# A change to a kernel

A Trainium2 kernel in raw Bass. Each change is traced through the code before it is run; then its result is given, and at the end why.

## The inputs

From the reference program:

~~~python
kernel_name = 'mk_decoder_preln_d1_seqx_r4_4040d3'
~~~

The reference program's inputs, by name, type and shape:

~~~text
x: float32 [16, 128, 256]
ctx_1024: float32 [16, 128, 256]
L0_attn_w_q: float32 [256, 256]
L0_attn_w_k: float32 [256, 256]
L0_attn_w_v: float32 [256, 256]
L0_xattn_Wq: float32 [8, 128, 256]
L0_xattn_bq: float32 [8, 128]
L0_xattn_Wk: float32 [8, 128, 256]
L0_xattn_bk: float32 [8, 128]
L0_xattn_Wv: float32 [8, 128, 256]
L0_xattn_bv: float32 [8, 128]
L0_xattn_Wc: float32 [256, 1024]
L0_xattn_bc: float32 [256]
L0_ffn_rw1: float32 [256, 256]
L0_ffn_rb1: float32 [256]
L0_ffn_rw2: float32 [256, 8]
L0_ffn_rb2: float32 [8]
L0_ffn_ew1: float32 [8, 256, 512]
L0_ffn_eb1: float32 [8, 512]
L0_ffn_ew2: float32 [8, 512, 256]
L0_ffn_eb2: float32 [8, 256]
~~~

## The kernel

This version passes the check below. Parts that the changes do not touch are left out, as marked.

~~~python
from contextlib import ExitStack
import numpy as np
import concourse.bass as bass
from concourse import mybir
F32 = mybir.dt.float32
F16 = mybir.dt.float16
BF16 = mybir.dt.bfloat16
U32 = mybir.dt.uint32
I32 = mybir.dt.int32
ALU = mybir.AluOpType
ACT = mybir.ActivationFunctionType
AX = mybir.AxisListType.X
P = 128
B, L, D = 16, 128, 256
GB = 4
G = B // GB
TOK = GB * L
KC = D // P
H, DH = 8, 128
DILATIONS = (1, 1, 2, 2, 4, 4, 8, 8)
WIN = 64
E, HID = 8, 512
MC = HID // P
PARTS = E + E // 2
EPS = 1e-5
NEG = -1e30
UP = 256.0
DOWN = 1.0 / (UP * UP)
MID = 16.0
MID_DOWN = 1.0 / (MID * UP)
ATTN_SCALE = DOWN * DOWN / float(D) ** 0.5
ROW = 2 * D + 2 * E
def bc(ap, shape):
    return ap.to_broadcast(shape)
class Room:
    def __init__(self, ap):
        self.ap, self.at = ap, 0
    def take(self, a, b):
        view = self.ap[:, self.at:self.at + a * b].rearrange("p (a b) -> p a b", a=a)
        self.at += a * b
        assert self.at <= self.ap.shape[1]
        return view
    def cells(self, n, dt=F32):
        words = -(-n * (2 if dt is F16 else 4) // 4)
        view = self.ap[:, self.at:self.at + words]
        self.at += words
        assert self.at <= self.ap.shape[1]
        return view if dt is F32 else view.bitcast(dt)
    def grid(self, a, b, dt=F32):
        return self.cells(a * b, dt).rearrange("p (a b) -> p a b", a=a)
SLOTS = 3
STEPS = 6
LAG = 2
TILES = (B * L * 2 + E * (P - 1)) // P
TRAIL = 2 * LAG + SLOTS
OLD = B - GB
CHOOSE, NEW_COUNTS, NEW_LANES = 3, 6, 8
FULL = -(-(OLD * L * 2 - E * (P - 1)) // P)
REST = (B * L * 2 - FULL * P + E * (P - 1)) // P
assert FULL + REST == TILES
WORDS_FULL = -(-FULL // STEPS)
WORDS = WORDS_FULL - (-REST // STEPS)
JO, JN = 2 * OLD, 2 * GB
FAR = 16384
SKIP = 8192
RW = ROW // 2
CONSTS = (("before", P), ("iota_p", P), ("iota_t", TILES), ("steps", B), ("less", E * E), ("token", B), ("iota8", E),
          ("ident", P), ("octal", STEPS))
def column(t):
    return t if t < FULL else t - FULL + WORDS_FULL * STEPS
def decoder(nc, a, out):
# ... lines 72 to 75 left out
    rows = nc.dram_tensor("rows", [B * L, ROW // 2], U32, kind="Internal").ap()
    picked = nc.dram_tensor("picked", [2 * B * L, D], F32, kind="Internal").ap()
    base = nc.dram_tensor("resid", [B * L, D], F32, kind="Internal").ap()
    split = nc.dram_tensor("split", [P, PARTS, MC, 2, D], F16, kind="Internal").ap()
    with ExitStack() as ctx:
        def sb(name, shape, dt=F32):
            return ctx.enter_context(nc.sbuf_tensor(name, shape, dt))
        def bank(name):
            return ctx.enter_context(nc.psum_tensor(name, [P, 512], F32))
        def sem(name):
            return ctx.enter_context(nc.semaphore(name))
# ... lines 87 to 94 left out
        before, iota_p, iota_t, steps, less, token, iota8, ident, octal = (cols[k] for k, _ in CONSTS)
# ... lines 96 to 105 left out
        cst = sb("cst", [P, 2 * P + 5 * P])
# ... lines 107 to 160 left out
        TPA, TPB, PJ, SC, OV, OP = 7, 6, 18, (8, 6), 2, 6
        PROJ = 14
        HALVES = (slice(0, GB // 2), slice(GB // 2, GB))
# ... lines 164 to 183 left out
        kept, waited = sem("kept"), sem("waited")
# ... lines 185 to 191 left out
        up_in, split_up_in, split_in = [sem(f"up_in{i}") for i in range(2)], sem("split_up_in"), sem("split_in")
        room = Room(small)
        hot_old, hot_new = room.cells(2 * OLD * E), room.cells(2 * GB * E)
        both = room.grid(B, E, F16)
        over, mixed = room.grid(E, B), room.grid(E, E)
        place_old, place_new, rest = room.grid(OLD, E), room.grid(GB, E), room.grid(OLD, E)
        later = room.grid(OLD, E)
        slot, sloti, ti, ri = room.cells(JO + JN), room.cells(JO + JN, I32), room.cells(JO + JN, I32), room.cells(JO + JN, I32)
        tf, rf = room.cells(JO + JN, F16), room.cells(JO + JN)
        sign, signed = room.cells(B), room.cells(JO + JN)
        inv, mag, size, isneg, iszero, dsum = (room.cells(REST) for _ in range(6))
        texp, digits = room.cells(WORDS * STEPS), room.grid(WORDS, STEPS)
        packed = room.cells(WORDS)
        below = room.grid(REST, E)
        pay = room.cells((JO + JN) * REST, F16)
        (count, full_n, full_first, quota, used, used_s, first_s, open_, off_o, off_n, rest_n, rest_first, last_t, shift_o,
         shift_n, left, left_n) = (room.cells(E) for _ in range(17))
        sooner, sooner_n = room.grid(G, TILES // SLOTS), room.cells(G)
        ends, ends_old = room.cells(G), room.cells(G - 1)
        hot_r = raws[:].bitcast(F16).rearrange("p (j n) -> p j n", n=P)
        room = Room(halved[:].bitcast(F32))
        b1, b2f, b2, b2l = room.cells(E * MC), room.cells(D), room.cells(D, F16), room.cells(D, F16)
        pick = room.cells(E * P, F16)
        hot_t = room.cells((JO + JN) * REST)
        placed = room.cells(2 * B * E)
        room = Room(cst)
        got = [room.cells(RW, U32) for _ in range(SLOTS)]
        room = Room(up_f[:, E // 2:E].rearrange("p e n -> p (e n)"))
        hT = [room.grid(MC, P) for _ in range(SLOTS)]
        hTh = [room.grid(MC, P, F16) for _ in range(SLOTS)]
        hTl = [room.grid(MC, P, F16) for _ in range(SLOTS)]
        xt = [room.grid(4, P, F16) for _ in range(SLOTS)]
        room = Room(wch[:].rearrange("p h d -> p (h d)").bitcast(F32))
        ys = [room.cells(D) for _ in range(SLOTS)]
        resid = v2[:].rearrange("p b n -> p (b n)").rearrange("p (b d) -> p b d", b=B)
        z0 = up_f[:, 0:E // 2].rearrange("p e n -> p (e n)").rearrange("p (b d) -> p b d", b=B)
        z1 = outs[:].rearrange("p (b d) -> p b d", b=B)
        beforeh, onesh, iotah = (sb(n, [P, P], F16) for n in ("beforeh", "onesh", "iotah"))
        gate = [sb(f"gate{s}", [P, 1]) for s in range(STEPS)]
        src_row, dst_row = sb("src_row", [P, TILES], U32), sb("dst_row", [P, TILES], U32)
        texp_i, packed_i = sb("texp_i", [P, WORDS * STEPS], I32), sb("packed_i", [P, WORDS], I32)
        early_i, euler = sb("early_i", [P, G], I32), sb("euler", [P, GB])
        tp, hb, yb = sc0, (pj0, pj1, op), (sc1, tpA, tpB)
        USE = OV * G
        RANK_OLD, TABLE_OLD, HIDDEN, LOGITS = USE + 1, USE + 2, (USE + 3, USE + 5), USE + 7
        RANK_NEW, TABLE_NEW = USE + 8, USE + 9
        small_in, b2_hi, b2_lo, b2_lo_in = (sem(n) for n in ("small_in", "b2_hi", "b2_lo", "b2_lo_in"))
        chain, counted, hot_t_done, pay_done, lanes_done = (
            sem(n) for n in ("chain", "counted", "hot_t_done", "pay_done", "lanes_done"))
        idx_done, dst_done, texp_done, packed_done = (sem(n) for n in ("idx_done", "dst_done", "texp_done", "packed_done"))
        gathered = [sem(f"gathered{s}") for s in range(SLOTS)]
        scattered = [sem(f"scattered{s}") for s in range(SLOTS)]
        tp_full, tp_free, gated = sem("tp_full"), sem("tp_free"), sem("gated")
        h_full, silu_done, h_hi, h_lo = (sem(n) for n in ("h_full", "silu_done", "h_hi", "h_lo"))
        y_full, y_free, y_part = sem("y_full"), sem("y_free"), sem("y_part")
        z0_in, z1_in = ([sem(f"z{k}_in{g}") for g in range(G)] for k in range(2))
        early_done, out_done = sem("early_done"), sem("out_done")
        summed, fin_done, resid_in = sem("summed"), sem("fin_done"), sem("resid_in")
        picked_t = picked.rearrange("(k g p b) d -> k g p b d", k=2, b=GB, g=G)
        out_t = out.rearrange("b p d -> (b p) d").rearrange("(g p b) d -> g p b d", b=GB, g=G)
        block = ctx.enter_context(nc.Block())
        @block.sync
        def _(sp):
            sp.sem_inc(row_out, 16)
            sp.dma_start(xg[:], x_t[0]).then_inc(xg_in, 16)
            sp.dma_start(w1f, w1a).then_inc(w1_in, 16)
            sp.dma_start(dc[:], disp).then_inc(const_in, 16)
            sp.dma_start(cg[:], c_t[0]).then_inc(cg_in, 16)
            sp.dma_start(wkf, w2a[:, :, 0:1024]).then_inc(wk_in, 16)
            sp.dma_start(cst[:], consts).then_inc(table_in, 16)
            sp.dma_start(bias[:], xbias).then_inc(table_in, 16)
            sp.dma_start(wvf, w2a[:, :, 1024:2048]).then_inc(wv_in, 16)
            sp.dma_start(wqf, w2a[:, :, 2048:3072]).then_inc(wq_in, 16)
            sp.dma_start(bcs[:], bcd.rearrange("(a n) -> a n", a=1).broadcast_to([P, D])).then_inc(bc_in, 16)
            sp.dma_start(wcf, wca).then_inc(wc_in, 16)
            sp.dma_start(r1f, rw1).then_inc(r_in, 16)
            sp.dma_start(rw2s[:], rw2).then_inc(r_in, 16)
            sp.dma_start(rb1s[:], rb1).then_inc(r_in, 16)
            sp.dma_start(rb2s[:], rb2.rearrange("(a n) -> a n", a=1).broadcast_to([P, E])).then_inc(r_in, 16)
            for k in range(2):
                sp.sem_inc(halves_out[k], 16)
            sp.sem_inc(base_out, 16)
            def part(c):
                sp.dma_start(raw[c % 2][:], staged[:, c]).then_inc(raw_in[c % 2], 16)
            def keep_part(c):
                sp.wait_ge(part_lo, c + 1)
                sp.dma_start(split[:, c], halves[c % 2][:]).then_inc(halves_out[c % 2], 16)
                if c + 2 < PARTS:
                    part(c + 2)
            def context(g):
                sp.wait_ge(c_lo, g)
                sp.dma_start(cg[:], c_t[g]).then_inc(cg_in, 16)
            def tokens(g):
                sp.wait_ge(ov_free, OV * (g - 1) + 2)
                sp.wait_ge(op_free, OP * (g - 1) + 2)
                sp.dma_start(xg[:], x_t[g]).then_inc(xg_in, 16)
            part(0)
            part(1)
            context(1)
            tokens(1)
            for r in range(G - 1):
                if r + 2 < G:
                    context(r + 2)
                keep_part(4 * r)
                sp.wait_ge(base_done, r + 1)
                sp.dma_start(base_t[r], x2[:]).then_inc(base_out, 16)
                keep_part(4 * r + 1)
                keep_part(4 * r + 2)
                if r + 2 < G:
                    tokens(r + 2)
                keep_part(4 * r + 3)
                sp.wait_ge(wrow2, r + 1)
                sp.dma_start(rows_t[r], row[:].bitcast(U32)).then_inc(row_out, 16)
            sp.wait_ge(pj_full[0], PJ * (G - 1) + PROJ)
            sp.wait_ge(pj_full[1], PJ * (G - 1) + PROJ)
            for i in range(2):
                sp.dma_start(up_f[:, 2 * i:2 * i + 2, :], late[:, 2 * i:2 * i + 2, :]).then_inc(up_in[i], 16)
            for k in range(2):
                sp.wait_ge(halves_out[k], 16 * (PARTS // 2) + 16)
            sp.dma_start(up[:, 0:E // 2], split[:, E:PARTS]).then_inc(split_up_in, 16)
            sp.dma_start(b1, eb1).then_inc(small_in, 16)
            sp.dma_start(b2f, eb2).then_inc(small_in, 16)
            sp.dma_start(pick, pick_expert).then_inc(small_in, 16)
            sp.wait_ge(sc_full[0], SC[0] * (G - 1) + 5)
            sp.wait_ge(sc_full[1], SC[1] * (G - 1) + 4)
            for i in range(4):
                sp.dma_start(down[:, 2 * i:2 * i + 2], split[:, 2 * i:2 * i + 2]).then_inc(split_in, 16)
            sp.wait_ge(b2_lo, 1)
            sp.dma_start(b2[E:2 * E, :], b2l[0:E, :]).then_inc(b2_lo_in, 16)
            sp.wait_ge(wrow2, G)
            sp.dma_start(rows_t[G - 1], row[:].bitcast(U32)).then_inc(row_out, 16)
            sp.wait_ge(base_done, G + 1)
            sp.dma_start(base_t[G - 1], x2[:]).then_inc(base_out, 16)
            sp.wait_ge(base_out, 16 * G + 16)
            sp.dma_start(resid.rearrange("p (g b) d -> p g b d", b=GB),
                         base.rearrange("(g p b) d -> p g b d", b=GB, g=G)).then_inc(resid_in, 16)
            sp.wait_ge(early_done, 1)
            def scattered_for(k):
                n = sp.value_load(early_i[0:1, k:k + 1], min_val=16, max_val=16 * (TILES // SLOTS))
                for s in range(SLOTS):
                    sp.wait_ge(scattered[s], n)
            scattered_for(0)
            for g in range(G):
                sp.dma_start(z0[:, g * GB:(g + 1) * GB], picked_t[0, g]).then_inc(z0_in[g], 16)
            for g in range(G - 1):
                scattered_for(g + 1)
                sp.dma_start(z1[:, g * GB:(g + 1) * GB], picked_t[1, g]).then_inc(z1_in[g], 16)
            for g in range(G - 1):
                sp.wait_ge(fin_done, g + 1)
                sp.dma_start(out_t[g], z0[:, g * GB:(g + 1) * GB]).then_inc(out_done, 16)
            sp.wait_ge(out_done, 16 * G)
        @block.gpsimd
        def _(pool):
            pool.memset(still[:], 0.0).then_inc(still_set, 1)
            pool.memset(nhalf[:], -0.5).then_inc(nhalf_set, 1)
            pool.memset(euler[:], 2.718281828459045).then_inc(nhalf_set, 1)
            pool.wait_ge(nhalf_set, 2)
            def power(k, n, bs=slice(0, GB)):
                pool.wait_ge(ln[k]["var"], n + 1)
                pool.tensor_tensor(rstd[:, bs], veps[:, bs], nhalf[:, bs], ALU.pow).then_inc(ln[k]["pow"], 1)
            def front(g, r=None):
                for i, dst in enumerate((qr, kr)):
                    pool.wait_ge(pj_free[0], PJ * g + i + 1)
                    pool.wait_ge(pj_free[1], PJ * g + i + 1)
                    if r is not None:
                        pool.wait_ge(max1, g)
                    pool.tensor_tensor(dst[:, 0, :], rope[:, 0, :], rope[:, 2, :], ALU.add)
                    pool.tensor_tensor(dst[:, 1, :], rope[:, 3, :], rope[:, 1, :], ALU.subtract)\
                        .then_inc(rope_add, 1)
                    if i == 0 and r is not None:
                        power(3, r)
                power(2, g)
                if r is None:
                    pool.wait_ge(bc_done, 1)
                pool.wait_ge(ln[2]["xn"], g + 1)
                pool.tensor_tensor(x1[:], x1[:], bcs[:].unsqueeze(1).to_broadcast([P, GB, D]), ALU.add)\
                    .then_inc(x1_bias, 1)
            def back(g, more):
                for n in range(8):
                    if n == 0 and more:
                        power(1, g + 1)
                    if n >= 2:
                        pool.wait_ge((tpA_full, tpB_full)[n % 2],
                                     (TPA * g + 3, TPB * g + 2)[n % 2] + (n - 2) // 2 + 1)
                    pool.wait_ge(inv2_done, 8 * g + n + 1)
                    for k in (slice(0, 2), slice(2, 4)):
                        pool.tensor_tensor(pn2[:, n % 2, k], p2[:, n % 2, k],
                                           inv2[:, n % 2, k].unsqueeze(2).to_broadcast([P, 2, P]), ALU.mult)\
                            .then_inc(norm2, 1)
            power(1, 0)
            pool.wait_ge(bc_in, 16)
            front(0)
            with pool.Fori(0, G - 1) as g:
                back(g, True)
                front(g + 1, g)
            back(G - 1, False)
            def gather(t):
                s = t % SLOTS
                if t >= SLOTS:
                    pool.wait_ge(tp_free, t - SLOTS + 1)
                    pool.wait_ge(gated, t - SLOTS + 1)
                known = B if t >= FULL else OLD
                pool.indirect_dma_start(got[s], None, rows[0:known * L],
                                        bass.IndirectOffsetOnAxis(src_row[:, t:t + 1], 0),
                                        bounds_check=known * L - 1, oob_is_err=False).then_inc(gathered[s], 16)
            def scatter(t):
                s = t % SLOTS
                if t == 0:
                    pool.wait_ge(dst_done, 1)
                if t == FULL:
                    pool.wait_ge(dst_done, 2)
                if t + LAG + 1 < TILES:
                    pool.wait_ge(h_lo, t + LAG + 1)
                pool.wait_ge(y_free, t + 2)
                pool.indirect_dma_start(picked, bass.IndirectOffsetOnAxis(dst_row[:, t:t + 1], 0), ys[s], None,
                                        bounds_check=2 * B * L - 1, oob_is_err=False).then_inc(scattered[s], 16)
            pool.wait_ge(row_out, 16 * (G - 1) + 16)
            pool.wait_ge(idx_done, 1)
            gather(0)
            gather(1)
            power(3, G - 1, HALVES[0])
            gather(2)
            power(3, G, HALVES[1])
            for t in range(SLOTS, TILES):
                if t == FULL:
                    pool.wait_ge(row_out, 16 * G + 16)
                    pool.wait_ge(idx_done, 2)
                gather(t)
                if t >= TRAIL:
                    scatter(t - TRAIL)
                if t == CHOOSE + 5:
                    pool.wait_ge(gdiff, G)
                    pool.tensor_tensor(ge[:], euler[:], gd[:], ALU.pow).then_inc(gexp, 1)
                if t == NEW_LANES + 5:
                    pool.wait_ge(hot_t_done, 1)
                    pool.tensor_tensor(pay.rearrange("p (j t) -> p j t", j=JO + JN),
                                       hot_t.rearrange("p (j t) -> p j t", j=JO + JN),
                                       signed.unsqueeze(2).to_broadcast([P, JO + JN, REST]), ALU.mult).then_inc(pay_done, 1)
            for t in range(TILES - TRAIL, TILES):
                scatter(t)
        @block.scalar
        def _(act):
            copy = lambda out, in_, scale=1.0: act.activation(out, in_, ACT.Copy, scale=scale)
            def high(k, n, dst, bs=slice(0, GB)):
                act.wait_ge(ln[k]["xn"], n + 1)
                copy(dst, xn[:, bs]).then_inc(ln[k]["hi"], 1)
            def early(g, part):
                if part == 0:
                    act.wait_ge(cg_in, 16 * (g + 1))
                    copy(cTh[:], cg[:], UP).then_inc(c_hi, 1)
                else:
                    act.wait_ge(tpA_full, TPA * (g - 1) + 3)
                    high(1, g, nh[:])
            def turned(g):
                act.wait_ge(tpA_full, TPA * g + 1)
                copy(xTh[:], tpA[:].bitcast(F16)).then_inc(tpA_free, 1)
            def project(g, kind, js):
                for j in js:
                    s = j % 2
                    if (kind, j) == (2, 4):
                        act.wait_ge(wc_lo, 1)
                    act.wait_ge(pj_full[s], PJ * g + 2 + 4 * kind + j // 2 + 1)
                    if kind == 1:
                        h0 = 512 * (j % 2)
                        copy(v2[:, j // 2, h0:h0 + 512], pj[s][:], DOWN).then_inc(pj_free[s], 1)
                    else:
                        out, b = ((kT, H + j), None, (qT, j))[kind]
                        act.activation(out[:, j, :], pj[s][:], ACT.Identity, bias=bias[:, b:b + 1],
                                       scale=DOWN).then_inc(pj_free[s], 1)
            def rows_high(r):
                act.wait_ge(row_out, 16 * r + 16)
                high(3, r, row[:, :, 0:D])
            def router(r, u0, u1):
                for m in range(KC):
                    act.wait_ge(sc_full[m], (u0, u1)[m] + 2)
                    act.activation(th[:, m, :], sc[m][:], ACT.Tanh, bias=rb1half[:, m:m + 1],
                                   scale=0.5 * DOWN).then_inc(r_tanh, 1)
            def gate_exp(r):
                act.wait_ge(gdiff, r + 1)
                act.activation(ge[:], gd[:], ACT.Exp).then_inc(gexp, 1)
            def part_high(r, k):
                c = k % 2
                act.wait_ge(raw_in[c], 32 * r + 16 * (k // 2) + 16)
                act.wait_ge(halves_out[c], 32 * r + 16 * (k // 2) + 16)
                copy(halves[c][:, :, 0, :], raw[c][:], UP).then_inc(part_hi, 1)
            def weights_high(i, q, src):
                act.wait_ge(q, 16)
                copy(w2h[:, :, 1024 * i:1024 * i + 1024], src, UP).then_inc(w2_hi, 1)
            def front(g, r=None):
                if r is not None:
                    part_high(r, 1)
                for i, (bank_, full, free, use) in enumerate(((ov, ov_full, ov_free, OV * g), (op, op_full, op_free, OP * g))):
                    act.wait_ge(full, use + 1)
                    copy(v1[:, 2 * i:2 * i + 2, :], bank_[:], DOWN).then_inc(free, 1)
                if r is None:
                    weights_high(1, wv_in, wvf)
                project(g, 0, range(2))
                if r is not None:
                    part_high(r, 2)
                    rows_high(r)
                project(g, 0, range(2, 4))
                if r is None:
                    weights_high(2, wq_in, wqf)
                act.wait_ge(neg1, g + 1)
                for b in range(GB):
                    last = act.activation(p1[:, b, :], sc0[:, b * P:(b + 1) * P], ACT.Exp,
                                          bias=nm1[:, b:b + 1], scale=ATTN_SCALE, accum_out=sum1[:, b:b + 1])
                last.then_inc(sc_free[0], 1)
                project(g, 0, range(4, 8))
                act.wait_ge(tpA_full, TPA * g + 2)
                copy(pT1[:], tpA[:]).then_inc(tpA_free, 1)
                if r is not None:
                    act.wait_ge(sc_full[0], SC[0] * r + 7)
                    copy(rTh[:], sc0[:].bitcast(F16)).then_inc(sc_free[0], 1)
                project(g, 1, range(1))
                if r is not None:
                    part_high(r, 3)
                project(g, 1, range(1, 4))
                if r is not None:
                    act.wait_ge(rope_add, 2 * g + 2)
                    router(r, SC[0] * r + 6, SC[1] * r + 4)
                else:
                    act.wait_ge(r_in, 64)
                    copy(r1h[:], r1f, UP).then_inc(r1_hi, 1)
                    copy(rb1half[:], rb1s[:], 0.5).then_inc(r1_hi, 1)
                    project(g, 1, range(4, 6))
                high(2, g, nh[:])
                project(g, 1, range(4 if r is not None else 6, 8))
                act.wait_ge(tpA_full, TPA * g + 3)
                copy(xTh[:], tpA[:].bitcast(F16)).then_inc(tpA_free, 1)
                if r is None:
                    act.wait_ge(wc_in, 16)
                    copy(wch[:], wcf, UP).then_inc(wc_hi, 1)
                else:
                    gate_exp(r)
            def up_high(i):
                act.wait_ge(up_in[i], 16)
                e = slice(E // 2 + 2 * i, E // 2 + 2 * i + 2)
                copy(up[:, e, :, 0, :].rearrange("p e m d -> p (e m) d"),
                     up_f[:, 2 * i:2 * i + 2, :].rearrange("p e (m d) -> p (e m) d", m=MC), UP).then_inc(up_hi, 1)
            def back(g, more):
                project(g, 2, range(5))
                for n in range(8 + 4):
                    if n >= 4:
                        m = n - 4
                        hh = 4 * (m % 2)
                        if m >= 4:
                            act.wait_ge(op_full, OP * g + 2 + m // 2 - 1)
                        act.wait_ge(pj_full[m % 2], PJ * g + PROJ + m // 2 + 1)
                        copy(oTh[:, (m // 2) % 2, hh:hh + 4, :].rearrange("p a b -> p (a b)"), pj[m % 2][:], MID)\
                            .then_inc(o_hi, 1)
                    if more and n == 8:
                        early(g + 1, 0)
                    if more and n == 11:
                        part_high(g, 0)
                        turned(g + 1)
                    if not more and n in (4, 6):
                        up_high((4, 6).index(n))
                    if not more and n == 8:
                        act.preload_act_table(ACT.Silu)
                    if not more and n == 10:
                        act.wait_ge(small_in, 48)
                        copy(b2, b2f, UP).then_inc(b2_hi, 1)
                    if n >= 8:
                        continue
                    s = n % 2
                    if n >= 2:
                        act.wait_ge(norm2, 16 * g + 2 * n - 2)
                    act.wait_ge(neg2, 8 * g + n + 1)
                    for i in range(4):
                        last = act.activation(p2[:, s, i, :], sc[s][:, i * P:(i + 1) * P], ACT.Exp,
                                              bias=nm2[:, s, i:i + 1], scale=1.0,
                                              accum_out=sum2[:, s, i:i + 1])
                    last.then_inc(sc_free[s], 1)
                    if more and n == 0:
                        early(g + 1, 1)
            act.wait_ge(w1_in, 16)
            copy(w1h, w1f, UP).then_inc(w1_hi, 1)
            high(1, 0, nh[:])
            act.wait_ge(cg_in, 16)
            copy(cTh[:], cg[:], UP).then_inc(c_hi, 1)
            turned(0)
            weights_high(0, wk_in, wkf)
            front(0)
            act.wait_ge(r1_hi, 2)
            with act.Fori(0, G - 1) as g:
                back(g, True)
                front(g + 1, g)
            back(G - 1, False)
            def last_high(h):
                high(3, G - 1 + h, row[:, HALVES[h], 0:D], HALVES[h])
            def last_turned(h):
                act.wait_ge(tpA_full, TPA * G + h + 1)
                t = slice(h * 2 * P, (h + 1) * 2 * P)
                copy(rTh[:, :, t], tpA[:].bitcast(F16).rearrange("p (c t) -> p c t", c=KC)[:, :, t]).then_inc(tpA_free, 1)
            def last_hidden(h):
                act.wait_ge(ov_full, HIDDEN[h] + KC - 1)
                for m in range(KC):
                    t = slice(h * 2 * P, (h + 1) * 2 * P)
                    act.activation(th[:, m, t], ov[:, m * 2 * P:(m + 1) * 2 * P], ACT.Tanh, bias=rb1half[:, m:m + 1],
                                   scale=0.5 * DOWN).then_inc(last_tanh, 1)
            def take(t):
                act.wait_ge(tp_full, t + 1)
                copy(xt[t % SLOTS][:].rearrange("p a b -> p (a b)"), tp[:].bitcast(F16)[:, 0:4 * P]).then_inc(tp_free, 1)
            def silu(t):
# ... lines 597 to 601 left out
                e = act.value_load(texp_i[0:1, bass.ds(column(t), 1)], min_val=0, max_val=E - 1)
                act.wait_ge(h_full, t + 1)
                for m in range(MC):
                    last = act.activation(hT[s][:, m, :], hb[s][:, m * P:(m + 1) * P], ACT.Silu,
# ... lines 606 to 635 left out
            def norm(k, n, src, bs=slice(0, GB)):
                for b in range(bs.start, bs.stop):
                    last = dve.bn_stats(stats[:, b, :], src[:, b, :])
                last.then_inc(ln[k]["stats"], 1)
                dve.wait_ge(ln[k]["stats"], n + 1)
                dve.sem_inc(waited, 1)
                for b in range(bs.start, bs.stop):
                    last = dve.bn_aggr(mv[:, b, :], stats[:, b, :])
                last.then_inc(ln[k]["aggr"], 1)
                dve.wait_ge(ln[k]["aggr"], n + 1)
                dve.tensor_scalar(veps[:, bs], mv[:, bs, 1], EPS, None, ALU.add).then_inc(ln[k]["var"], 1)
            def normed(k, n, src, bs=slice(0, GB)):
                dve.wait_ge(ln[k]["pow"], n + 1)
                dve.tensor_scalar(rstd_up[:, bs], rstd[:, bs], UP, None, ALU.mult).then_inc(ln[k]["rstd"], 1)
                dve.wait_ge(ln[k]["rstd"], n + 1)
                for b in range(bs.start, bs.stop):
                    last = dve.tensor_scalar(xn[:, b, :], src[:, b, :], mv[:, b, 0:1], rstd_up[:, b:b + 1],
                                             ALU.subtract, ALU.mult)
                last.then_inc(ln[k]["xn"], 1)
            def low(k, n, hi, dst, bs=slice(0, GB)):
                dve.wait_ge(ln[k]["xn"], n + 1)
                dve.wait_ge(ln[k]["hi"], n + 1)
                dve.tensor_tensor(dst, xn[:, bs], hi, ALU.subtract).then_inc(ln[k]["lo"], 1)
            def context_low(g):
                dve.wait_ge(c_hi, g + 1)
                dve.scalar_tensor_tensor(out=cTl[:], in0=cg[:], scalar=UP, in1=cTh[:], op0=ALU.mult,
                                         op1=ALU.subtract).then_inc(c_lo, 1)
            def early(g, part):
                if part == 0:
                    dve.wait_ge(xg_in, 16 * (g + 1))
                    norm(1, g, xg)
                elif part == 1:
                    normed(1, g, xg)
                elif part == 2:
                    context_low(g)
                else:
                    dve.wait_ge(tpB_full, TPB * (g - 1) + 2)
                    low(1, g, nh[:], nl[:])
            def turned(g):
                dve.wait_ge(tpB_full, TPB * g + 1)
                dve.tensor_copy(xTl[:], tpB[:].bitcast(F16)).then_inc(tpB_free, 1)
            def weights_low2(i, src):
                dve.wait_ge(w2_hi, i + 1)
                dve.scalar_tensor_tensor(out=w2l[:, :, 1024 * i:1024 * i + 1024], in0=src, scalar=UP,
                                         in1=w2h[:, :, 1024 * i:1024 * i + 1024], op0=ALU.mult,
                                         op1=ALU.subtract).then_inc(w2_lo, 1)
            def part_low(r, k):
                dve.wait_ge(part_hi, 4 * r + k + 1)
                dve.scalar_tensor_tensor(out=halves[k % 2][:, :, 1, :], in0=raw[k % 2][:], scalar=UP,
                                         in1=halves[k % 2][:, :, 0, :], op0=ALU.mult, op1=ALU.subtract).then_inc(part_lo, 1)
            def weights_low(i):
                dve.wait_ge(up_hi, i + 1)
                e = slice(E // 2 + 2 * i, E // 2 + 2 * i + 2)
                dve.scalar_tensor_tensor(out=up[:, e, :, 1, :].rearrange("p e m d -> p (e m) d"),
                                         in0=up_f[:, 2 * i:2 * i + 2, :].rearrange("p e (m d) -> p (e m) d", m=MC),
                                         scalar=UP, in1=up[:, e, :, 0, :].rearrange("p e m d -> p (e m) d"),
                                         op0=ALU.mult, op1=ALU.subtract).then_inc(up_lo, 1)
            def base_half(h):
                bs = HALVES[h]
                dve.wait_ge(ln[3]["xn"], G + h)
                dve.scalar_tensor_tensor(out=x2[:, bs], in0=xn[:, bs], scalar=1.0 / UP, in1=x2[:, bs], op0=ALU.mult,
                                         op1=ALU.add).then_inc(base_done, 1)
            def rows_low_half(h):
                bs = HALVES[h]
                low(3, G - 1 + h, row[:, bs, 0:D], row[:, bs, D:2 * D], bs)
            def last_turned(h):
                dve.wait_ge(tpB_full, TPB * G + h + 1)
                t = slice(h * 2 * P, (h + 1) * 2 * P)
                dve.tensor_copy(rTl[:, :, t], tpB[:].bitcast(F16).rearrange("p (c t) -> p c t", c=KC)[:, :, t])\
                    .then_inc(tpB_free, 1)
            def last_hidden(h):
                t = slice(h * 2 * P, (h + 1) * 2 * P)
                dve.wait_ge(last_tanh, KC * (h + 1))
                for m in range(KC):
                    dve.tensor_scalar(xb[:, m, t], ov[:, m * 2 * P:(m + 1) * 2 * P], DOWN, rb1s[:, m:m + 1],
                                      ALU.mult, ALU.add).then_inc(ov_free, 1)
                    dve.wait_ge(ov_free, HIDDEN[h] + m)
                    dve.scalar_tensor_tensor(out=xb[:, m, t], in0=th[:, m, t], scalar=1.0, in1=xb[:, m, t],
                                             op0=ALU.add, op1=ALU.mult).then_inc(last_hid, 1)
            def rows_low(r):
                normed(3, r, x2)
                dve.wait_ge(ln[3]["xn"], r + 1)
                dve.scalar_tensor_tensor(out=x2[:], in0=xn[:], scalar=1.0 / UP, in1=x2[:], op0=ALU.mult,
                                         op1=ALU.add).then_inc(base_done, 1)
                low(3, r, row[:, :, 0:D], row[:, :, D:2 * D])
            def router_turned(r, u1):
                dve.wait_ge(sc_full[1], u1 + 1)
                dve.tensor_copy(rTl[:], sc1[:].bitcast(F16)).then_inc(sc_free[1], 1)
            def router(r, u0, u1):
                for m in range(KC):
                    dve.wait_ge(r_tanh, KC * r + m + 1)
                    dve.tensor_scalar(xb[:, m, :], sc[m][:], DOWN, rb1s[:, m:m + 1], ALU.mult, ALU.add)\
                        .then_inc(sc_free[m], 1)
                    dve.wait_ge(sc_free[m], (u0, u1)[m] + 2)
                    dve.scalar_tensor_tensor(out=xb[:, m, :], in0=th[:, m, :], scalar=1.0, in1=xb[:, m, :],
                                             op0=ALU.add, op1=ALU.mult).then_inc(r_hid, 1)
# ... lines 732 to 839 left out
            def done(ins):
                step[0] += 1
                ins.then_inc(chain, 1)
            def settled():
                dve.wait_ge(chain, step[0])
# ... lines 845 to 860 left out
            def over_experts(v, n):
                return v.unsqueeze(1).to_broadcast([P, n, E])
            def prefix(dst, src):
                done(dve.tensor_tensor(mixed, over_experts(src, E), less.rearrange("p (a b) -> p a b", a=E), ALU.mult))
                settled()
                done(dve.tensor_reduce(dst, mixed, AX, ALU.add))
            def slots_of(hot_k, place, first_j, n):
                at = 2 * E * (first_j // 2)
                flat = placed[:, at:at + 2 * n * E]
                done(dve.tensor_tensor(flat.rearrange("p (k c) -> p k c", k=2), hot_k.rearrange("p (k c) -> p k c", k=2),
                                       place.rearrange("p b e -> p (b e)").unsqueeze(1).to_broadcast([P, 2, n * E]), ALU.mult))
                settled()
                done(dve.tensor_reduce(slot[:, first_j:first_j + 2 * n], flat.rearrange("p (j e) -> p j e", e=E), AX, ALU.add))
            def tile_experts(first, tiles, count_, at):
                done(dve.tensor_tensor(last_t, first, tiles, ALU.add))
                settled()
                done(dve.tensor_tensor(below[:, 0:count_, :], over_experts(last_t, count_),
                                       iota_t[:, 0:count_].unsqueeze(2).to_broadcast([P, count_, E]), ALU.is_le))
                settled()
                done(dve.tensor_reduce(texp[:, at:at + count_], below[:, 0:count_, :], AX, ALU.add))
                settled()
                done(dve.tensor_scalar(texp[:, at:at + count_], texp[:, at:at + count_], float(E - 1), None, ALU.min))
            def pack(w0, w1):
                settled()
                c = slice(w0 * STEPS, w1 * STEPS)
                dve.tensor_copy(texp_i[:, c], texp[:, c]).then_inc(texp_done, 1)
                done(dve.tensor_tensor(digits[:, w0:w1, :], texp[:, c].rearrange("p (i s) -> p i s", s=STEPS),
                                       octal.unsqueeze(1).to_broadcast([P, w1 - w0, STEPS]), ALU.mult))
                settled()
                done(dve.tensor_reduce(packed[:, w0:w1], digits[:, w0:w1, :], AX, ALU.add))
                settled()
                dve.tensor_copy(packed_i[:, w0:w1], packed[:, w0:w1]).then_inc(packed_done, 1)
            def lane_rows(j0, j1):
                dve.tensor_tensor(hot_r[:, j0:j1, :], iotah[:].unsqueeze(1).to_broadcast([P, j1 - j0, P]),
                                  rf[:, j0:j1].unsqueeze(2).to_broadcast([P, j1 - j0, P]), ALU.is_equal).then_inc(lanes_done, 1)
            def constants():
                dve.tensor_copy(beforeh[:], before)
                dve.tensor_copy(iotah[:], iota_p)
                dve.memset(onesh[:], 1.0)
                done(dve.memset(texp, 0.0))
            def old_counts():
                dve.wait_ge(ov_full, RANK_OLD)
                done(dve.tensor_copy(count, ov[:, OLD * E:(OLD + 1) * E]))
                settled()
                done(dve.scalar_tensor_tensor(out=over[:, :, 0:OLD], in0=count.unsqueeze(2).to_broadcast([P, E, OLD]),
                                              scalar=-float(P - 1), in1=steps[:, 0:OLD].unsqueeze(1).to_broadcast([P, E, OLD]),
                                              op0=ALU.add, op1=ALU.is_gt))
                settled()
                done(dve.tensor_reduce(full_n, over[:, :, 0:OLD], AX, ALU.add))
            def old_tiles():
                settled()
                prefix(full_first, full_n)
                settled()
                done(dve.tensor_scalar(quota, full_first, -1.0, float(FULL), ALU.mult, ALU.add))
                settled()
                done(dve.scalar_tensor_tensor(out=used, in0=quota, scalar=0.0, in1=full_n, op0=ALU.max, op1=ALU.min))
                dve.tensor_scalar(first_s, full_first, float(P), None, ALU.mult)
                settled()
                done(dve.tensor_scalar(used_s, used, float(P), None, ALU.mult))
# ... lines 920 to 956 left out
            def sources(use, n, at):
                dve.wait_ge(ov_full, use)
                dve.tensor_copy(inv[:, 0:n], ov[:, 0:n]).then_inc(ov_free, 1)
                dve.wait_ge(ov_free, use)
                done(dve.scalar_tensor_tensor(out=mag[:, 0:n], in0=inv[:, 0:n], scalar=-1.0, in1=inv[:, 0:n], op0=ALU.mult,
                                              op1=ALU.max))
                settled()
                dve.tensor_scalar(src_row[:, at:at + n], mag[:, 0:n], -1.0, 0.0, ALU.add, ALU.max).then_inc(idx_done, 1)
            def targets(n, at):
                dve.tensor_scalar(size[:, 0:n], mag[:, 0:n], -1.0, None, ALU.add)
                dve.tensor_scalar(isneg[:, 0:n], inv[:, 0:n], 0.0, float(B * L), ALU.is_lt, ALU.mult)
                done(dve.tensor_scalar(iszero[:, 0:n], inv[:, 0:n], 0.0, float(SKIP), ALU.is_equal, ALU.mult))
                settled()
                done(dve.tensor_tensor(dsum[:, 0:n], size[:, 0:n], isneg[:, 0:n], ALU.add))
                settled()
                dve.tensor_tensor(dst_row[:, at:at + n], dsum[:, 0:n], iszero[:, 0:n], ALU.add).then_inc(dst_done, 1)
            def new_counts():
                dve.wait_ge(ov_full, RANK_NEW)
                done(dve.tensor_tensor(left, ov[:, GB * E:(GB + 1) * E], open_, ALU.add))
                settled()
                done(dve.tensor_tensor(over, left.unsqueeze(2).to_broadcast([P, E, B]),
                                       steps.unsqueeze(1).to_broadcast([P, E, B]), ALU.is_gt))
                settled()
                done(dve.tensor_reduce(left_n, over, AX, ALU.add))
            def new_tiles():
                settled()
                prefix(rest_first, left_n)
                settled()
                done(dve.scalar_tensor_tensor(out=shift_o, in0=rest_first, scalar=float(P), in1=off_o, op0=ALU.mult, op1=ALU.add))
                settled()
                done(dve.tensor_tensor(shift_n, shift_o, rest_n, ALU.add))
            def new_places():
                settled()
                dve.tensor_tensor(place_new, ov[:, 0:GB * E].rearrange("p (b e) -> p b e", b=GB), over_experts(shift_n, GB),
                                  ALU.add).then_inc(ov_free, 1)
                done(dve.tensor_tensor(place_old, rest, over_experts(shift_o, OLD), ALU.add))
                dve.wait_ge(ov_free, RANK_NEW)
                settled()
                slots_of(hot_old, place_old, 0, OLD)
                slots_of(hot_new, place_new, JO, GB)
# ... lines 997 to 1010 left out
            def counts_of_ends():
                dve.tensor_copy(ends[:, G - 1:G], place_new[:, 0, E - 1:E])
                done(dve.tensor_scalar(ends[:, 0:G - 1], ends_old, shift_o[:, E - 1:E], -float(FAR), ALU.add, ALU.add))
                settled()
                done(dve.scalar_tensor_tensor(out=sooner, in0=iota_t.rearrange("p (n s) -> p n s", s=SLOTS)[:, :, 0].unsqueeze(1)
                                              .to_broadcast([P, G, TILES // SLOTS]), scalar=float(P),
                                              in1=ends.unsqueeze(2).to_broadcast([P, G, TILES // SLOTS]),
                                              op0=ALU.mult, op1=ALU.is_lt))
                settled()
                done(dve.tensor_reduce(sooner_n, sooner, AX, ALU.add))
                settled()
                dve.tensor_scalar(early_i[:], sooner_n, 16.0, 16.0, ALU.mult, ALU.max).then_inc(early_done, 1)
            def hidden_low(t):
                s = t % SLOTS
                dve.wait_ge(h_hi, t + 1)
                dve.scalar_tensor_tensor(out=hTl[s][:], in0=hT[s][:], scalar=MID, in1=hTh[s][:], op0=ALU.mult,
                                         op1=ALU.subtract).then_inc(h_lo, 1)
            def take(t):
                s = t % SLOTS
                if t in (0, FULL):
                    dve.wait_ge(texp_done, (0, FULL).index(t) + 1)
                e = dve.value_load(texp_i[0:1, bass.ds(column(t), 1)], min_val=0, max_val=E - 1)
                dve.wait_ge(gathered[s], 16 * (t // SLOTS + 1))
                if t >= STEPS:
                    dve.wait_ge(y_free, t - STEPS + 2)
                dve.tensor_scalar(gate[t % STEPS][:], got[s].bitcast(F32)[:, bass.ds(e + D, 1)], MID_DOWN, None,
                                  ALU.mult).then_inc(gated, 1)
            def weigh_out(t):
                s = t % SLOTS
                if t >= SLOTS:
                    dve.wait_ge(scattered[s], 16 * (t // SLOTS))
                dve.wait_ge(y_full, t + 1)
                g = gate[t % STEPS]
                dve.tensor_scalar(ys[s], yb[s][:, 0:D], g[:], None, ALU.mult).then_inc(y_part, 1)
                dve.wait_ge(y_part, t + 1)
                dve.scalar_tensor_tensor(out=ys[s], in0=yb[s][:, D:2 * D], scalar=g[:], in1=ys[s],
                                         op0=ALU.mult, op1=ALU.add).then_inc(y_free, 1)
            def back(g, more):
                def sums(n):
                    s = n % 2
                    dve.wait_ge(sc_free[s], (SC[0] * g + 1, SC[1] * g)[s] + n // 2 + 1)
                    if n >= 2:
                        dve.wait_ge(norm2, 16 * g + 2 * n - 2)
                    dve.reciprocal(inv2[:, s, :], sum2[:, s, :]).then_inc(inv2_done, 1)
                def transposed(m):
                    full, free, src = ((tpA_full, tpA_free, tpA), (tpB_full, tpB_free, tpB))[m % 2]
                    dve.wait_ge(full, ((TPA * g + 3), (TPB * g + 2))[m % 2] + m // 2 + 1)
                    if m >= 2:
                        dve.wait_ge(pj_full[m % 2], PJ * g + PROJ + m // 2)
                    dve.tensor_copy(pT2[:, m % 2].rearrange("p a b -> p (a b)"), src[:]).then_inc(free, 1)
                def outputs_low(m):
                    hh = 4 * (m % 2)
                    dve.wait_ge(o_hi, 8 * g + m + 1)
                    dve.scalar_tensor_tensor(out=oTl[:, (m // 2) % 2, hh:hh + 4, :].rearrange("p a b -> p (a b)"),
                                             in0=pj[m % 2][:], scalar=MID,
                                             in1=oTh[:, (m // 2) % 2, hh:hh + 4, :].rearrange("p a b -> p (a b)"),
                                             op0=ALU.mult, op1=ALU.subtract).then_inc(pj_free[m % 2], 1)
# ... lines 1068 to 1223 left out
        def _(pe):
            def transposes(bankA, bankB, hi, lo, fullA, fullB, lows, n):
                for dst, src, full in ((bankA, hi, fullA), (bankB, lo, fullB)):
                    if full is fullB:
                        pe.wait_ge(lows, n)
                    view = dst[:].bitcast(F16)
                    for c in range(KC):
                        for b in range(GB):
                            last = pe.transpose(view[:, c * TOK + b * P:c * TOK + (b + 1) * P],
                                                src(b, c), identh[:])
                    last.then_inc(full, 1)
            def three(out, whi, wlo, xhi, xlo):
                terms = [(c, w, v) for c in range(KC) for w, v in ((whi, xhi), (whi, xlo), (wlo, xhi))]
                for i, (c, w, v) in enumerate(terms):
                    last = pe.matmul(out, w(c), v(c), start=(i == 0), stop=(i == len(terms) - 1))
                return last
            def turn_tokens(g, after=True):
                pe.wait_ge(ln[1]["hi"], g + 1)
                if after:
                    pe.wait_ge(tpA_free, TPA * g)
                    pe.wait_ge(tpB_free, TPB * g)
                transposes(tpA, tpB, lambda b, c: nh[:, b, c * P:(c + 1) * P],
                           lambda b, c: nl[:, b, c * P:(c + 1) * P], tpA_full, tpB_full, ln[1]["lo"], g + 1)
# ... lines 1247 to 1261 left out
            def turn_rows(r, u0, u1):
                pe.wait_ge(ln[3]["hi"], r + 1)
                pe.wait_ge(sc_free[0], u0)
                pe.wait_ge(sc_free[1], u1)
                transposes(sc0, sc1, lambda b, c: row[:, b, c * P:(c + 1) * P],
                           lambda b, c: row[:, b, D + c * P:D + (c + 1) * P], sc_full[0], sc_full[1],
                           ln[3]["lo"], r + 1)
            def router_hidden(r, u0, u1):
                pe.wait_ge(r1_hi, 2)
                pe.wait_ge(r1_lo, 1)
                pe.wait_ge(sc_free[0], u0 + 1)
                pe.wait_ge(sc_free[1], u1 + 1)
                for m in range(KC):
                    three(sc[m][:], lambda c: r1h[:, c, m * P:(m + 1) * P], lambda c: r1l[:, c, m * P:(m + 1) * P],
                          lambda c: rTh[:, c, :], lambda c: rTl[:, c, :]).then_inc(sc_full[m], 1)
            def logits(r, u0):
                pe.wait_ge(r_in, 64)
                pe.wait_ge(r_hid, KC * (r + 1))
                pe.wait_ge(sc_free[0], u0 + 2)
                for b in range(GB):
                    for m in range(KC):
                        last = pe.matmul(sc0[:, b * E:(b + 1) * E], xb[:, m, b * P:(b + 1) * P], rw2s[:, m, :],
                                         start=(m == 0), stop=(m == KC - 1))
                last.then_inc(sc_full[0], 1)
# ... lines 1286 to 1355 left out
            def ranks(bs, use_counted, free):
                n_all = bs.stop - bs.start
                pe.wait_ge(counted, use_counted)
                pe.wait_ge(ov_free, free)
                pe.matmul(ov[:, 0:n_all * E], beforeh[:], both[:, bs].rearrange("p b e -> p (b e)"), start=True, stop=True,
                          skip_group_check=True)
                for b in range(n_all):
                    n = n_all - b
                    ins = pe.matmul(ov[:, (b + 1) * E:(n_all + 1) * E].rearrange("p (n e) -> p n e", n=n), onesh[:],
                                    both[:, bs.start + b:bs.start + b + 1, :].to_broadcast([P, n, E]), start=False, stop=True,
                                    skip_group_check=True)
                ins.then_inc(ov_full, 1)
            def table(entries, tiles, paid, lanes, free):
                pe.wait_ge(ov_free, free)
                pe.wait_ge(pay_done, paid)
                pe.wait_ge(lanes_done, lanes)
                for j in range(entries):
                    ins = pe.matmul(ov[:, 0:tiles], hot_r[:, j, :], pay[:, j * tiles:(j + 1) * tiles],
                                    start=(j == 0), stop=(j == entries - 1))
                ins.then_inc(ov_full, 1)
            def turn(t):
                s = t % SLOTS
                pe.wait_ge(gathered[s], 16 * (t // SLOTS + 1))
                pe.wait_ge(tp_free, t)
                g = got[s].bitcast(F16)
                v = tp[:].bitcast(F16)
                for j in range(4):
                    ins = pe.transpose(v[:, j * P:(j + 1) * P], g[:, j * P:(j + 1) * P], identh[:])
                ins.then_inc(tp_full, 1)
# ... lines 1385 to 1388 left out
                def turn_quad(m):
                    dst, full, free, use = ((tpA, tpA_full, tpA_free, TPA * g + 3),
                                            (tpB, tpB_full, tpB_free, TPB * g + 2))[m % 2]
                    pe.wait_ge(free, use + m // 2)
                    for i in range(4):
                        if i % 2 == 0:
                            pe.wait_ge(norm2, 16 * g + 2 * m + i // 2 + 1)
                        last = pe.transpose(dst[:, i * P:(i + 1) * P], pn2[:, m % 2, i, :], ident)
                    last.then_inc(full, 1)
# ... lines 1398 to 1455 left out
            def keep_warm(bank_, count):
                for _ in range(count):
                    pe.matmul(bank_[:], still[:, 0:P], still[:], start=True, stop=True, skip_group_check=True)
# ... lines 1459 to 1485 left out
            def last_hidden(h):
                t = slice(h * 2 * P, (h + 1) * 2 * P)
                pe.wait_ge(tpA_free, TPA * G + h + 1)
                pe.wait_ge(tpB_free, TPB * G + h + 1)
                pe.wait_ge(ov_free, HIDDEN[h] - 1)
                for m in range(KC):
                    three(ov[:, m * 2 * P:(m + 1) * 2 * P], lambda c: r1h[:, c, m * P:(m + 1) * P],
                          lambda c: r1l[:, c, m * P:(m + 1) * P], lambda c: rTh[:, c, t], lambda c: rTl[:, c, t])\
                        .then_inc(ov_full, 1)
            def last_logits():
                pe.wait_ge(last_hid, KC * 2)
                pe.wait_ge(ov_free, LOGITS - 1)
                for b in range(GB):
                    for m in range(KC):
                        last = pe.matmul(ov[:, b * E:(b + 1) * E], xb[:, m, b * P:(b + 1) * P], rw2s[:, m, :],
                                         start=(m == 0), stop=(m == KC - 1))
                last.then_inc(ov_full, 1)
            LOAD_AT = 4
# ... lines 1504 to 1506 left out
            def load(i):
                pe.reg_load(next_turn, packed_i[0:1, i:i + 1])
            def experts():
                w = pe.snap(next_turn, min_val=0, max_val=E ** STEPS - 1)
                return [(w >> (3 * k)) & (E - 1) for k in range(STEPS)]
            def step(t, e, before):
# ... lines 1513 to 1515 left out
                for m in range(MC):
# ... lines 1517 to 1523 left out
                    if m == MC - 1 and e is not None:
                        ins.then_inc(h_full, 1)
                    if before is None:
                        continue
# ... lines 1528 to 1574 left out
def extra_data(np, n, data):
    f = np.float32
    p = np.arange(P)
    row = lambda v: np.tile(np.asarray(v, f), (P, 1))
# ... lines 1579 to 1583 left out
    data["pick_expert"] = np.repeat(np.tile(16.0 * np.eye(E), (2, 1)), P, axis=1).astype(np.float16)
# ... lines 1585 to 1591 left out
def build(nc, a, out):
    decoder(nc, a, out)
# ... lines 1594 to 1606 left out
def kernel(**inputs):
# ... lines 1608 to 1610 left out
    def chunks(a):
        return a.reshape(KC, P, -1).transpose(1, 0, 2)
# ... lines 1613 to 1631 left out
    for name, a in data.items():
        arrays["in_" + name] = np.ascontiguousarray(a)
        aps[name] = nc.dram_tensor("in_" + name, a.shape, mybir.dt.from_np(a.dtype), kind="ExternalInput").ap()
    out = nc.dram_tensor("out", [B, L, D], F32, kind="ExternalOutput").ap()
# ... lines 1636 to 1639 left out
~~~

## The check

Each version is built for the chip and then run in the instruction-level simulator with its race detector on. The run must end, and the outputs must be finite and agree with the reference within bounds. A version can fail by a data race, a semaphore race, a deadlock, NaN or inf, wrong values, a read of memory that it has not written, or a refusal by the build. The simulator fills memory that was never written with NaN and refuses most reads of bytes that still belong to an earlier tile. The race detector takes semaphore waits and drains, with what follows from them, as order. Queue order serves between TensorE's matmuls and transposes, except in the row-tile case below; on another engine it does not order a compute instruction's write after an earlier compute instruction's read, whatever the distance. It also counts as data races, when nothing orders them, two engines on one PSUM bank and 32-partition quadrant, reads included; two matmuls from different row tiles of one tiling mode into one bank and quadrant; and two Pool instructions in which different Q7 cores both read or both write the same 16 partitions, the cores being counted from each operand's start partition. A wait on an engine's compute instruction covers its earlier compute instructions. Most reads of SBUF or PSUM bytes last written under another tensor's name are refused, padding included.

## Change 1, to the kernel above

~~~diff
--- before.py
+++ after.py
@@ -390,6 +390,8 @@
                 if t >= SLOTS:
                     pool.wait_ge(tp_free, t - SLOTS + 1)
                     pool.wait_ge(gated, t - SLOTS + 1)
+                if t > SLOTS:
+                    pool.wait_ge(h_full, t - SLOTS)
                 known = B if t >= FULL else OLD
                 pool.indirect_dma_start(got[s], None, rows[0:known * L],
                                         bass.IndirectOffsetOnAxis(src_row[:, t:t + 1], 0),
~~~

### Trace

1. The diff has one hunk, in `gather(t)` on the Pool queue. For `t > SLOTS` (3) it adds `pool.wait_ge(h_full, t - SLOTS)` before the indirect DMA into `got[s]`. No buffer, shape, index or increment changes. The semaphore touched is `h_full`, which is only read.

2. Values. `TILES` = (4096 + 1016) // 128 = 39; OLD = 12, so `FULL` = ceil(2056 / 128) = 17 and `REST` = 22. `TRAIL` = 2*2 + 3 = 7. The new waits are: t=4 needs 1, t=8 needs 5, t=13 needs 10, t=17 needs 14, t=38 needs 35. `gather(0)` to `gather(3)` gain none.

3. Is the count per tile? The increment is `if m == MC - 1 and e is not None: ins.then_inc(h_full, 1)`, and the Scalar side waits `act.wait_ge(h_full, t + 1)` once for tile t. So `h_full >= t - 3` means that the hidden matmuls of tiles 0 to t-4 have finished. The largest threshold, 35, is below the 39 tiles. The count rises from one engine and no clear is printed, so a second waiter cannot be satisfied by a different increment. That closes the semaphore-race question.

4. Is `h_full` in scope? It comes from `h_full, silu_done, h_hi, h_lo = (sem(n) ...)`, before the block. A semaphore wait on the Pool queue is legal and touches no PSUM.

5. Can it form a cycle through TensorE order? Suspicion: TensorE may issue `turn(t)`, which waits for `gathered[s]`, before `step(t-4)`. The printed `take` writes `xt[t % SLOTS]` and waits only for `tp_full >= t + 1`. So `take(t-1)` reuses the buffer of tile t-4 and must already be ordered after its hidden matmuls: either `turn(t-1)` is issued after `step(t-4)`, or the Scalar queue passes `silu(t-4)` first. `turn(t)` has `pe.wait_ge(tp_free, t)`, hence follows `take(t-1)`. In both cases `step(t-4)` is ahead of `turn(t)` on the in-order matmul queue, so tile t-4 does not need gather t by this path.

6. Numbers for step 5. At t=4, tile 0 is needed and `gather(0)` is already issued. At t=5, tile 1. At t=20, tile 16, gathered by then; `turn(20)` follows `take(19)`, which reuses `xt[1]` of tile 16. At t=38, tile 34. The wait always names a tile four back.

7. Can it cycle through scatter? The down product interleaved into `step(t-4)` is of tile t-6 if the lag is `LAG`; its bank needs `weigh_out(t-9)`, and that waits for `scattered[s]` at `16 * ((t - 9) // 3)`, meaning `scatter(t-12)`. Pool issues that scatter at iteration t-5, before `gather(t)`. For t=7 no scatter is needed, since tile 3 has interleaved tile 1 and `weigh_out` waits for scatters only from its tile 3 on. No cycle there.

8. Other Pool work behind the new wait: the `gexp` power at t=8 and `pay_done` at t=13. Before `gexp`, `scatter(1)` already waits for `h_lo >= 4` and `y_free >= 3`; the new wait adds tile 4's hidden matmuls. Before `pay_done`, `scatter(6)` already waits for `h_lo >= 9` and `y_free >= 8`; the new wait adds tile 9. A deadlock through `pay_done` would need TensorE to place the new `table`, which has `pe.wait_ge(pay_done, paid)`, ahead of tile 9. `NEW_COUNTS` is 6, which points to the counts being consumed after tile 4. The queue position of the second `table` is in omitted lines, so this margin of one tile stays open.

9. Early start: do tiles 0 to 3 need Pool work placed after gather 4? `power(3, G - 1, HALVES[0])` and `power(3, G, HALVES[1])` are issued before `gather(3)`. The weights come through the sync queue, whose printed waits before `split_in` name no Pool gather or scatter. No dependence is visible.

10. Data order: a wait can only delay the write of `got[s]`; the existing `tp_free` and `gated` waits still protect its readers. Values are unaffected.

11. Weighing: nothing printed fails. The riskiest new wait is at t=13, whose only threat is an unseen `table` position; the general cycle is closed by `pe.wait_ge(tp_free, t)` with the `xt` reuse. The forecast is a pass, with deadlock as the remaining alternative.

Verdict before the run: it passes the check (chance of passing: 77 in 100).

### Result

The version passed the check. It also gave the right result on a Trainium2 chip.

## Why change 1 passed

A near version failed with a data race:

~~~text
RaceCondition: Single-core race (core 0)
READ(cst) without proper synchronization with prior op WRITE(cst) that updates gathered0 to 32, but this READ only waited on gathered0 >= 16. The prior op is SDMA packets on SWDGE queue 0 (qPoolDynamic) engines 0,1,2,3,4,5,6,7,8,9,10,11,12,13,14,15 (#3 on engine 0).
Prior Instruction I-390 :  PL DMACopy out=[dt.uint32@cst_set:[[896, 128], [1, 264]]] in=[dt.uint32@rows_set:[[264, 1536], [1, 264]], dt.uint32@src_row_set+3:[[39, 128], [1, 1]], R[Pool_val_1535_388]] queue=qPoolDynamic mode=Copy oob_is_err=False cce_op=AluOpType.bypass single_packet=False ant_dge_precooked=False  update:S[gathered0]+=16
[cut]
~~~

From that version to this one:

~~~diff
--- before.py
+++ after.py
@@ -390,7 +390,7 @@
                 if t >= SLOTS:
                     pool.wait_ge(tp_free, t - SLOTS + 1)
+                    pool.wait_ge(gated, t - SLOTS + 1)
                 if t > SLOTS:
                     pool.wait_ge(h_full, t - SLOTS)
-                    pool.wait_ge(gated, t - SLOTS + 1)
                 known = B if t >= FULL else OLD
                 pool.indirect_dma_start(got[s], None, rows[0:known * L],
~~~

The place most easily broken is the reuse of a gather slot. `got[s]` has `SLOTS` = 3 buffers, so `gather(3)` is the first to overwrite one, `got[0]`. Its readers for tile 0 are the transposes in `turn(0)` and the gate read in the Vector engine's `take(0)`, which waits `gathered[s]` for 16 and then increments `gated`.

In this version `pool.wait_ge(gated, t - SLOTS + 1)` stands under `if t >= SLOTS`, so `gather(3)` waits for `gated` >= 1, and every later gather likewise. The new `h_full` wait starts only at t = 4 and protects nothing that was unprotected.

The near version had the `gated` wait under `if t > SLOTS`, which leaves out t = 3. Its message matches: the write uses `src_row_set+3`, covers 264 words at the start of `cst`, and raises `gathered0` to 32, while the read waited only for 16. The reader is cut off; it is likely the gate read in `take(0)`, since `turn(0)` precedes the Scalar `take(0)` that raises `tp_free`.

The check takes semaphore waits and drains as order, with what follows from them, so the gather that overwrites a slot needs waits that cover each reader of that slot; the message reports the same unordered pair from the other side, as a read that came after the overwrite. The new wait closes no cycle, as the run ended in the simulator and, by a separate result, the chip gave the right values. The near version on a chip: not run.

The trace in hindsight. Step 10 decides the matter: the kept `tp_free` and `gated` waits protect the readers of `got[s]`. It did not work the boundary t = 3, where `gated` >= 1 is the wait that the near version lost.

The recounts hold: 39 tiles, `FULL` 17, `REST` 22, thresholds 1 at t = 4 and 35 at t = 38. `scatter(1)` waits for `h_lo` >= 4 and `scatter(6)` for `h_lo` >= 9, as step 8 says.

Steps 5 and 7 inferred the order in `step`, which is partly left out, and step 8 left the position of the second `table` open. The finished run settles that the new waits at t = 8 and t = 13 do not deadlock. Step 11 ranked deadlock as the main risk; the near run shows the slot overwrite as another.

To carry over. When a wait is added to a guarded slot-reuse sequence, check the first trip that reuses a slot, here t = `SLOTS`, and confirm that the wait for each reader still runs on that trip.
